# A change to a kernel

A Trainium2 kernel in raw Bass. Each change is traced through the code before it is run; then its result is given, and at the end why.

## The inputs

The reference program's inputs, by name, type and shape:

~~~text
L0_attn_data: float32 [2, 512, 512]
L0_attn_weight: float32 [512, 512]
L0_attn_mask: int32 [512, 512]
L0_ffn_w_gate: float32 [1376, 512]
L0_ffn_b_gate: float32 [1376]
L0_ffn_w_up: float32 [1376, 512]
L0_ffn_b_up: float32 [1376]
L0_ffn_w_down: float32 [512, 1376]
L0_ffn_b_down: float32 [512]
L1_attn_Wqkv: float32 [512, 384]
L1_attn_bqkv: float32 [384]
L1_attn_Wo: float32 [128, 512]
L1_attn_bo: float32 [512]
L1_ffn_w_gate: float32 [1376, 512]
L1_ffn_w_up: float32 [1376, 512]
L1_ffn_w_down: float32 [512, 1376]
~~~

## The kernel

This version passes the check below. Parts that the changes do not touch are left out, as marked.

~~~python
from contextlib import ExitStack
import concourse.bass as bass
from concourse import mybir
P = 128
D = 512
KC = D // P
SEQ = 512
TT = SEQ // P
NSTREAM = 2
INTER = 1376
NI = -(-INTER // P)
BLK = 32
EPS = 1e-5
QSCALE = 128.0
ATT_SCALE = 1.0 / float(P) ** 0.5
NPASS = 2 * NSTREAM
ALU = mybir.AluOpType
ACT = mybir.ActivationFunctionType
F32 = mybir.dt.float32
F32R = mybir.dt.float32r
BF16 = mybir.dt.bfloat16
I16 = mybir.dt.int16
I32 = mybir.dt.int32
AX = mybir.AxisListType.X
def build_two_layers(nc, x_in, w_mix, mask, ffn_gu, ffn_d, b_gate, b_up, b_down, w_qkv, b_qk, b_v,
                     w_o, b_o, identity, block_ones, out):
    with ExitStack() as ctx:
        def sb(name, shape, dt=F32):
            return ctx.enter_context(nc.sbuf_tensor(name, shape, dt))
        def sem(name):
            return ctx.enter_context(nc.semaphore(name))
# ... lines 32 to 42 left out
        g_hi = sb("g_hi", [P, 2, SEQ], F32R)
        g_lo = sb("g_lo", [P, 2, SEQ], F32R)
        z = sb("z", [P, TT, D])
        y = sb("y", [P, TT, D])
        mag = sb("mag", [P, SEQ])
        sgn = sb("sgn", [P, SEQ], BF16)
        rnd = sb("rnd", [P, SEQ], I16)
        over = sb("over", [P, SEQ], BF16)
        floor = sb("floor", [P, SEQ], BF16)
        signed = sb("signed", [P, SEQ], BF16)
        stage = sb("stage", [P, KC, D])
        maskb = sb("maskb", [P, KC, D], I32)
        wide_hi = sb("wide_hi", [P, KC, D], F32R)
        wide_lo = sb("wide_lo", [P, KC, D], F32R)
# ... lines 57 to 60 left out
        qkv = sb("qkv", [P, 3, SEQ])
        qkv_hi = sb("qkv_hi", [P, 3, SEQ], F32R)
        qkv_lo = sb("qkv_lo", [P, 3, SEQ], F32R)
        prob = sb("prob", [P, 2, SEQ])
        out_mag = y
        out_sgn = prob[:].rearrange("p a b -> p (a b)").bitcast(BF16).rearrange("p (t b) -> p t b", t=TT)
        ident = sb("ident", [P, P])
        ones_blk = sb("ones_blk", [P, P])
        blk_rows = sb("blk_rows", [P, KC * D // BLK])
# ... lines 70 to 76 left out
        stats = sb("stats", [P, 2, TT, 6])
        mv = sb("mv", [P, 2, TT, 2])
        var_eps = sb("var_eps", [P, 2, TT])
        rstd = sb("rstd", [P, 2, TT])
        neg_mr = sb("neg_mr", [P, TT])
        minus_half = sb("minus_half", [P, TT])
        row_max = sb("row_max", [P, 2])
        neg_max = sb("neg_max", [P, 2])
        row_sum = sb("row_sum", [P, 2])
        inv_sum = sb("inv_sum", [P, 2])
        acc = ctx.enter_context(nc.psum_tensor("acc", [P, TT, D], F32))
        ring = ctx.enter_context(nc.psum_tensor("ring", [P, 4, 512], F32))
        x_loaded = [sem(f"x_loaded{t}") for t in range(NSTREAM * TT)]
# ... lines 90 to 94 left out
        in_stats, in_aggr, in_var, in_rstd = map(sem, ["in_stats", "in_aggr", "in_var", "in_rstd"])
        y_ready, transposed, xT_hi_ready, xT_lo_ready = map(
            sem, ["y_ready", "transposed", "xT_hi_ready", "xT_lo_ready"])
        acc_ready, z_ready, mag_ready, sgn_ready, out_mag_ready, out_sgn_ready, out_stats, out_aggr, out_var, out_rstd, out_nmr, u_ready, x_updated = map(
            sem, ["acc_ready", "z_ready", "mag_ready", "sgn_ready", "out_mag_ready", "out_sgn_ready", "out_stats", "out_aggr", "out_var", "out_rstd",
                  "out_nmr", "u_ready", "x_updated"])
        blk_summed, blk_spread, keep_ready, mix_hi_ready, mix_lo_ready = map(
            sem, ["blk_summed", "blk_spread", "keep_ready", "mix_hi_ready", "mix_lo_ready"])
        masked = [sem(f"masked{k}") for k in range(KC)]
        wgu_hi_ready, wgu_lo_ready, wd_hi_ready, wd_lo_ready = map(
            sem, ["wgu_hi_ready", "wgu_lo_ready", "wd_hi_ready", "wd_lo_ready"])
        gate_ready, up_ready, down_done, silu_done, prod_ready, g_hi_ready, g_ready, trunc_step = map(
            sem, ["gate_ready", "up_ready", "down_done", "silu_done", "prod_ready", "g_hi_ready",
                  "g_ready", "trunc_step"])
# ... lines 109 to 111 left out
        scored, maxed, max_scaled, exp_done, sum_inverted, prob_ready = map(
            sem, ["scored", "maxed", "max_scaled", "exp_done", "sum_inverted", "prob_ready"])
        prob_transposed, pT_hi_ready, pT_lo_ready = map(
            sem, ["prob_transposed", "pT_hi_ready", "pT_lo_ready"])
        mixed, oT_hi_ready, oT_lo_ready = map(sem, ["mixed", "oT_hi_ready", "oT_lo_ready"])
        half_set = sem("half_set")
        def f32(ap):
            return ap.bitcast(F32)
        def pass_bank(p):
            return (2 * NI * p) % 4
        def bank(r):
            return ring[:, r % 4, :]
        def tok(t):
            return slice(t * P, (t + 1) * P)
        def wait_acc_free(eng, n, t):
            if 1 <= n <= 2:
                eng.wait_ge(u_ready, 4 * (n - 1) + t + 1)
            elif 3 <= n <= 6:
                eng.wait_ge(z_ready, 4 * (n - 3) + t + 1)
            elif n == 7:
                eng.wait_ge(out_mag_ready, t + 1)
        def mask_weights(eng, k):
            return eng.tensor_tensor(f32(maskb[:, k]).rearrange("p (b c) -> p b c", c=BLK),
                                     stage[:, k].rearrange("p (b c) -> p b c", c=BLK),
                                     keep[:, k].unsqueeze(2).broadcast_to([P, D // BLK, BLK]), ALU.mult)
        def wait_down(eng, p, i, off=0):
            if i == 1 and p > 0:
                eng.wait_ge(acc_ready, 4 * (p + 1 if p <= NSTREAM else p + 3) + TT)
            elif i >= 2 or p > 0:
                eng.wait_ge(down_done, off + ((NI - 1) * p + max(i - 1, 0)))
        n_out = [1, 2, 5, 6]
        n_in = [3, 4, 7, None]
        block = ctx.enter_context(nc.Block())
        @block.sync
        def _(sp):
# ... lines 147 to 184 left out
                for i in range(NI - 3, NI):
                    load(i)
            for t in range(NSTREAM * TT):
                sp.wait_ge(x_updated, 3 * NSTREAM * TT + t + 1)
                sp.dma_start(out[t], x[:, t]).then_inc(stored, 16)
            sp.wait_ge(stored, 16 * NSTREAM * TT)
        @block.gpsimd
        def _(pool):
            G = nc.gpsimd
            G.memset(minus_half[:], -0.5).then_inc(half_set, 1)
            pool.wait_ge(half_set, 1)
            def before(n):
                pool.wait_ge(in_var, n + 1)
                G.tensor_tensor(rstd[:, 0], var_eps[:, 0], minus_half[:], ALU.pow).then_inc(in_rstd, 1)
            def after(n):
                pool.wait_ge(out_var, n + 1)
                G.tensor_tensor(rstd[:, 1], var_eps[:, 1], minus_half[:], ALU.pow).then_inc(out_rstd, 1)
# ... lines 202 to 209 left out
            def tile(g, par, ahead=True):
                if ahead:
                    split_gu_lo(g + 2, par)
                split_d_lo(g, par)
            def ffn(p):
                g0, last = NI * p, p == NPASS - 1
                if not last:
                    after(n_out[p])
                for i in range(3):
                    tile(g0 + i, (g0 + i) % 2)
                    if i == 1 and not last:
                        before(n_in[p])
                if last:
                    after(n_out[p])
                if p == 0:
                    pool.wait_ge(attw_hi_ready, 1)
                    G.tensor_tensor(wqkv_lo[:].rearrange("p k m -> p (k m)"), stage[:, 0:3].rearrange("p a b -> p (a b)"),
                                    f32(wqkv_hi[:].rearrange("p k m -> p (k m)")), ALU.subtract).then_inc(attw_lo_ready, 1)
                    pool.wait_ge(attw_hi_ready, 2)
                    G.tensor_tensor(wo_lo[:], stage[:, 3], f32(wo_hi[:]), ALU.subtract).then_inc(attw_lo_ready, 1)
                with pool.Fori(0, (NI - 3) // 2 - last) as j:
                    for h in (3, 4):
                        tile(2 * j + (g0 + h), (g0 + h) % 2)
                if last:
                    for i in (NI - 2, NI - 1):
                        tile(g0 + i, (g0 + i) % 2, ahead=False)
            def attention(s):
                n = 3 + s
                after(n)
                for t in range(TT):
                    pool.wait_ge(u_ready, 4 * n + t + 1)
                    x_t = x[:, 4 * (n % 2) + t]
                    G.tensor_tensor(x_t, x_t, z[:, t], ALU.add).then_inc(x_updated, 1)
                before(n + 2)
            before(0)
            for k in range(KC // 2, KC):
                pool.wait_ge(keep_ready, 1)
                pool.wait_ge(mix_loaded, 16)
                mask_weights(G, k).then_inc(masked[k], 1)
            before(1)
            for g in range(2):
                split_gu_lo(g, g)
            after(0)
# ... lines 253 to 256 left out
            attention(1)
            ffn(2)
            ffn(3)
            for t in range(TT):
                pool.wait_ge(out_var, 8 + t)
                G.tensor_tensor(rstd[:, 1, t:t + 1], var_eps[:, 1, t:t + 1], minus_half[:, 0:1], ALU.pow).then_inc(out_rstd, 1)
        @block.scalar
        def _(act):
            def split_gu_hi(g, par):
                act.wait_ge(gu_loaded[par], (g // 2 + 1) * 16 if isinstance(g, int) else g * 8 + (16 - 8 * par))
                src = raw_gu[:, par].rearrange("p (a b) -> p a b", a=2)
                nc.scalar.copy(wgu_hi[:, par].rearrange("p a k m -> p a (k m)"), src).then_inc(wgu_hi_ready, 1)
            def split_d_hi(g, par):
                act.wait_ge(d_loaded[par], (g // 2 + 1) * 16 if isinstance(g, int) else g * 8 + (16 - 8 * par))
                nc.scalar.copy(wd_hi[:, par], raw_d[:, par]).then_inc(wd_hi_ready, 1)
            def xT_hi_tiles(n, r):
                s = n % 2
                for t in range(TT):
                    act.wait_ge(transposed, 4 * n + t + 1)
                    nc.scalar.copy(xT_hi[:, s, :, tok(t)],
                                   bank(r + t).rearrange("p (k m) -> p k m", k=KC)).then_inc(xT_hi_ready, 1)
            def normalise(n, tiles=range(TT)):
                for t in tiles:
                    act.wait_ge(out_nmr, n + 1 + (t if n == 7 else 0))
                    src = acc if n < 2 else z
                    if n < 2 and n > 0:
                        act.wait_ge(x_updated, 4 * (n - 1) + t + 1)
                    nc.scalar.activation(z[:, t], src[:, t], ACT.Identity, bias=neg_mr[:, t:t + 1],
                                         scale=rstd[:, 1, t:t + 1]).then_inc(u_ready, 1)
            def magnitudes(n, tiles=range(TT)):
                for t in tiles:
                    act.wait_ge(acc_ready, 4 * n + t + 1)
                    if n == 6:
                        act.wait_ge(transposed, 4 * 8)
                    else:
                        act.wait_ge(z_ready, 4 * (6 - 2) + t + 1)
                    nc.scalar.activation(out_sgn[:, t], acc[:, t], ACT.Sign).then_inc(out_sgn_ready, 1)
                    nc.scalar.activation(out_mag[:, t], acc[:, t], ACT.Abs, scale=QSCALE).then_inc(out_mag_ready, 1)
            def tile(p, i, par, b, first=False, ahead=True, j=None):
                layer, down_wait = p // NSTREAM, (p, i, 0 if j is None else 2 * j)
                g = NI * p + i
                if j is not None:
# ... lines 299 to 344 left out
            def attention(s):
# ... lines 346 to 353 left out
                def exp(t):
                    m = 4 * s + t
                    act.wait_ge(max_scaled, m + 1)
                    if m >= 2:
                        act.wait_ge(prob_transposed, m - 1)
                    nc.scalar.activation(prob[:, m % 2], acc[:, t], ACT.Exp, bias=neg_max[:, m % 2:m % 2 + 1],
                                         scale=ATT_SCALE, accum_out=row_sum[:, m % 2:m % 2 + 1]).then_inc(exp_done, 1)
                def pT_hi(t):
                    act.wait_ge(prob_transposed, 4 * s + t + 1)
                    nc.scalar.copy(wide_hi[:, :, tok(t)],
                                   bank(r + 3 + t).rearrange("p (k m) -> p k m", k=KC)).then_inc(pT_hi_ready, 1)
                def oT_hi(h):
                    act.wait_ge(mixed, 2 * s + h + 1)
                    c = slice(h * SEQ // 2, (h + 1) * SEQ // 2)
                    nc.scalar.copy(qkv_hi[:, 0, c], bank(r + 3)[:, c]).then_inc(oT_hi_ready, 1)
                normalise(3 + s, (0, 1))
                exp(0)
                exp(1)
                normalise(3 + s, (2, 3))
                pT_hi(0)
                exp(2)
                act.wait_ge(v_full, s + 1)
                nc.scalar.copy(qkv_hi[:, 2], qkv[:, 2]).then_inc(v_hi_ready, 1)
                pT_hi(1)
                exp(3)
                pT_hi(2)
                oT_hi(0)
                pT_hi(3)
                oT_hi(1)
                xT_hi_tiles(5 + s, r)
            xT_hi_tiles(0, 0)
            for k in range(KC):
                act.wait_ge(masked[k], 1)
                nc.scalar.copy(wide_hi[:, k], f32(maskb[:, k])).then_inc(mix_hi_ready, 1)
            xT_hi_tiles(1, 0)
            for g in range(2):
                split_gu_hi(g, g)
            normalise(0)
            xT_hi_tiles(2, 0)
            act.wait_ge(bias_loaded, 16 * 6)
            ffn(0)
            ffn(1)
# ... lines 396 to 402 left out
        def _(dve):
            V = nc.vector
            def stats_before(n):
                s = n % 2
                for t in range(TT):
                    if n < 2:
                        dve.wait_ge(x_loaded[4 * s + t], 16)
                    else:
                        dve.wait_ge(x_updated, 4 * (n - 2) + t + 1)
                    V.bn_stats(stats[:, 0, t], x[:, 4 * s + t]).then_inc(in_stats, 1)
                for t in range(TT):
                    dve.wait_ge(in_stats, 4 * n + t + 1)
                    V.bn_aggr(mv[:, 0, t], stats[:, 0, t]).then_inc(in_aggr, 1)
                dve.wait_ge(in_aggr, 4 * n + TT)
                V.tensor_scalar(var_eps[:, 0], mv[:, 0, :, 1], EPS, None, ALU.add).then_inc(in_var, 1)
            def scale_before(n):
                dve.wait_ge(in_rstd, n + 1)
                for t in range(TT):
                    if n >= 1:
                        dve.wait_ge(transposed, 4 * (n - 1) + t + 1)
                    V.tensor_scalar(y[:, t], x[:, 4 * (n % 2) + t], mv[:, 0, t, 0:1], rstd[:, 0, t:t + 1],
                                    ALU.subtract, ALU.mult).then_inc(y_ready, 1)
            def xT_low(n, r):
                s = n % 2
                for t in range(TT):
                    dve.wait_ge(xT_hi_ready, 4 * n + t + 1)
                    V.tensor_tensor(xT_lo[:, s, :, tok(t)], bank(r + t).rearrange("p (k m) -> p k m", k=KC),
                                    f32(xT_hi[:, s, :, tok(t)]), ALU.subtract).then_inc(xT_lo_ready, 1)
            def truncate(mag_ap, sgn_ap, dst, count, done, wait_sgn, dst_free=None):
                V.tensor_scalar(rnd[:], mag_ap, 128.0, None, ALU.min).then_inc(trunc_step, 1)
                dve.wait_ge(trunc_step, count + 1)
                V.tensor_tensor(over[:], mag_ap, rnd[:], ALU.is_lt).then_inc(trunc_step, 1)
                dve.wait_ge(trunc_step, count + 2)
                V.tensor_tensor(floor[:], rnd[:], over[:], ALU.subtract).then_inc(trunc_step, 1)
                dve.wait_ge(trunc_step, count + 3)
                wait_sgn()
                V.tensor_tensor(signed[:], floor[:], sgn_ap, ALU.mult).then_inc(trunc_step, 1)
                dve.wait_ge(trunc_step, count + 4)
                if dst_free is not None:
                    dst_free()
                V.tensor_scalar(dst, signed[:], 127.0, None, ALU.min).then_inc(done, 1)
            def truncate_result(n, t):
                dve.wait_ge(out_mag_ready, 4 * (n - 6) + t + 1)
                if n == 7:
                    dve.wait_ge(x_updated, 4 * 6 + t + 1)
                truncate(out_mag[:, t], out_sgn[:, t], z[:, t], trunc_count(n, t), z_ready,
                         lambda: dve.wait_ge(out_sgn_ready, 4 * (n - 6) + t + 1))
            def result_stats(n, t):
                if n >= 2:
                    dve.wait_ge(z_ready, 4 * (n - 2) + t + 1)
                    src = z
                else:
                    dve.wait_ge(acc_ready, 4 * n + t + 1)
                    src = acc
                V.bn_stats(stats[:, 1, t], src[:, t]).then_inc(out_stats, 1)
                return src
            def variances(n):
                for t in range(TT):
                    dve.wait_ge(out_stats, 4 * n + t + 1)
                    V.bn_aggr(mv[:, 1, t], stats[:, 1, t]).then_inc(out_aggr, 1)
                dve.wait_ge(out_aggr, 4 * n + TT)
# ... lines 464 to 472 left out
            def shift_after(n):
                dve.wait_ge(out_rstd, n + 1)
                V.scalar_tensor_tensor(out=neg_mr[:], in0=mv[:, 1, :, 0], scalar=-1.0, in1=rstd[:, 1],
                                       op0=ALU.mult, op1=ALU.mult).then_inc(out_nmr, 1)
            def shift_last(t):
                dve.wait_ge(out_rstd, 8 + t)
                V.scalar_tensor_tensor(out=neg_mr[:, t:t + 1], in0=mv[:, 1, t, 0:1], scalar=-1.0, in1=rstd[:, 1, t:t + 1],
                                       op0=ALU.mult, op1=ALU.mult).then_inc(out_nmr, 1)
            def residual(n, tiles=range(TT)):
                s = n % 2
                for t in tiles:
                    dve.wait_ge(u_ready, 4 * n + t + 1)
                    V.tensor_tensor(x[:, 4 * s + t], x[:, 4 * s + t], z[:, t], ALU.add).then_inc(x_updated, 1)
            def trunc_count(n, t):
                if n == 7:
                    return 4 * (2 * NI + TT + t)
                return 4 * (NI + t + (1 if t >= 2 else 0))
            def pass_trunc_count(p, i):
                if p == 2:
                    return 4 * i
                return 4 * (NI + i + (TT if i >= 1 else 2))
            def tile(p, i, par, b, first=False, truncs=0, j=None):
                layer, down_wait = p // NSTREAM, (p, i, 0 if j is None else 2 * j)
                g = NI * p + i
                if j is not None:
                    i, g = 2 * j + i, 2 * j + g
                dve.wait_ge(silu_done, g + 1)
                dve.wait_ge(up_ready, g + 1)
                if layer == 0:
                    if not first:
                        dve.wait_ge(g_ready, g - 1)
                    V.scalar_tensor_tensor(out=prod[:, par], in0=bank(b + 1), scalar=bu[:, bass.ds(i, 1)],
                                           in1=sil[:, par], op0=ALU.add, op1=ALU.mult).then_inc(prod_ready, 1)
                else:
                    dve.wait_ge(g_ready, g - 1)
                    V.tensor_tensor(prod[:, par], bank(b + 1), sil[:, par], ALU.mult).then_inc(prod_ready, 1)
                if layer == 0:
                    dve.wait_ge(g_hi_ready, g + 1)
                    V.tensor_tensor(g_lo[:, par], prod[:, par], f32(g_hi[:, par]), ALU.subtract).then_inc(g_ready, 1)
                else:
                    dve.wait_ge(mag_ready, g - (NSTREAM * NI - 1))
                    truncate(mag[:], sgn[:], g_hi[:, par], truncs, g_ready,
                             lambda: dve.wait_ge(sgn_ready, g - (NSTREAM * NI - 1)),
                             lambda: wait_down(dve, *down_wait))
            def ffn(p):
                g0, last = NI * p, p == NPASS - 1
                r0 = pass_bank(p)
                def one(i):
                    tile(p, i, (g0 + i) % 2, r0 + 2 * i, first=p == 0 and i < 2,
                         truncs=pass_trunc_count(p, i) if p >= 2 else 0)
                if last:
                    truncate_result(6, 0)
                    truncate_result(6, 1)
                    one(0)
                    truncate_result(6, 2)
                    truncate_result(6, 3)
                    one(1)
                    for t in range(TT):
                        result_stats(6, t)
# ... lines 532 to 553 left out
            def attention(s):
                r, c = pass_bank(2), 3 + s
                def softmax_max(t):
                    m = 4 * s + t
                    q = slice(m % 2, m % 2 + 1)
                    dve.wait_ge(scored, m + 1)
                    V.reduce_max(row_max[:, q], acc[:, t], AX).then_inc(maxed, 1)
                    dve.wait_ge(maxed, m + 1)
                    if m >= 2:
                        dve.wait_ge(exp_done, m - 1)
                    V.tensor_scalar(neg_max[:, q], row_max[:, q], -ATT_SCALE, None, ALU.mult).then_inc(max_scaled, 1)
                def softmax_scale(t):
                    m = 4 * s + t
                    q = slice(m % 2, m % 2 + 1)
                    dve.wait_ge(exp_done, m + 1)
                    V.reciprocal(inv_sum[:, q], row_sum[:, q]).then_inc(sum_inverted, 1)
                    dve.wait_ge(sum_inverted, m + 1)
                    V.tensor_scalar(prob[:, m % 2], prob[:, m % 2], inv_sum[:, q], None, ALU.mult).then_inc(prob_ready, 1)
                def pT_low(t):
                    dve.wait_ge(pT_hi_ready, 4 * s + t + 1)
                    V.tensor_tensor(wide_lo[:, :, tok(t)], bank(r + 3 + t).rearrange("p (k m) -> p k m", k=KC),
                                    f32(wide_hi[:, :, tok(t)]), ALU.subtract).then_inc(pT_lo_ready, 1)
                def oT_low(h):
                    dve.wait_ge(oT_hi_ready, 2 * s + h + 1)
                    q = slice(h * SEQ // 2, (h + 1) * SEQ // 2)
                    V.tensor_tensor(qkv_lo[:, 0, q], bank(r + 3)[:, q], f32(qkv_hi[:, 0, q]),
                                    ALU.subtract).then_inc(oT_lo_ready, 1)
# ... lines 581 to 585 left out
                softmax_max(0)
                softmax_max(1)
                softmax_scale(0)
                dve.wait_ge(v_prod, s + 1)
                V.tensor_tensor(qkv[:, 2].rearrange("p (t d) -> p t d", t=TT),
                                bank(r + 2).rearrange("p (t d) -> p t d", t=TT),
                                bv[:].unsqueeze(1).broadcast_to([P, TT, P]), ALU.add).then_inc(v_full, 1)
                softmax_max(2)
                softmax_scale(1)
                pT_low(0)
                softmax_max(3)
                softmax_scale(2)
                dve.wait_ge(v_hi_ready, s + 1)
                V.tensor_tensor(qkv_lo[:, 2], qkv[:, 2], f32(qkv_hi[:, 2]), ALU.subtract).then_inc(v_lo_ready, 1)
                pT_low(1)
                softmax_scale(3)
                pT_low(2)
                stats_before(c + 2)
                oT_low(0)
                pT_low(3)
                scale_before(c + 2)
                oT_low(1)
                xT_low(c + 2, r)
            stats_before(0)
            scale_before(0)
            dve.wait_ge(mask_loaded, 16)
            V.reduce_sum(blk_rows[:], maskb[:].rearrange("p k (b c) -> p (k b) c", c=BLK), AX).then_inc(blk_summed, 1)
            dve.wait_ge(blk_spread, 1)
            V.tensor_scalar(keep[:].rearrange("p k b -> p (k b)"), acc[:, 0, 0:KC * D // BLK], 0.0, None,
                            ALU.is_gt).then_inc(keep_ready, 1)
            dve.wait_ge(keep_ready, 1)
            dve.wait_ge(mix_loaded, 16)
            for k in range(KC // 2):
                mask_weights(V, k).then_inc(masked[k], 1)
            xT_low(0, 0)
            for k in range(KC):
                dve.wait_ge(mix_hi_ready, k + 1)
                V.tensor_tensor(wide_lo[:, k], f32(maskb[:, k]), f32(wide_hi[:, k]), ALU.subtract).then_inc(mix_lo_ready, 1)
            stats_before(1)
            scale_before(1)
            xT_low(1, 0)
# ... lines 627 to 636 left out
            attention(1)
            ffn(2)
            ffn(3)
            for t in range(TT):
                truncate_result(7, t)
                result_stats(7, t)
                dve.wait_ge(out_stats, 4 * 7 + t + 1)
                V.bn_aggr(mv[:, 1, t], stats[:, 1, t]).then_inc(out_aggr, 1)
                dve.wait_ge(out_aggr, 4 * 7 + t + 1)
                V.tensor_scalar(var_eps[:, 1, t:t + 1], mv[:, 1, t, 1:2], EPS, None, ALU.add).then_inc(out_var, 1)
                if t >= 1:
                    shift_last(t - 1)
                if t >= 2:
                    residual(7, (t - 2,))
            shift_last(TT - 1)
            residual(7, (TT - 2, TT - 1))
        @block.tensor
        def _(pe):
            def product(dst, w, m, start, stop):
                terms = [(a, b) for a, b in ((w[0], m[0]), (w[0], m[1]), (w[1], m[0])) if a is not None and b is not None]
                for q, (a, b) in enumerate(terms):
# ... lines 658 to 668 left out
            def linear(n, w_hi, w_lo, before_last=None):
                s = n % 2
                for k in range(KC):
                    if n == 0:
                        pe.wait_ge(mix_lo_ready, k + 1)
                    if k == KC - 1 and before_last is not None:
                        before_last()
                    for t in range(TT):
# ... lines 677 to 704 left out
            def ffn(p):
                s, g0, layer = p % NSTREAM, NI * p, p // NSTREAM
                n = (2 if layer == 0 else 6) + s
                r0 = pass_bank(p)
                def gu(i, j=0, used=True):
                    gate_up(s, 2 * j + (g0 + i) if not isinstance(j, int) else g0 + i, (g0 + i) % 2, r0 + 2 * i, used)
                def dn(i, j=0, **kw):
                    down(layer, n, 2 * j + (g0 + i) if not isinstance(j, int) else g0 + i, (g0 + i) % 2, **kw)
                pe.wait_ge(xT_lo_ready, 4 * n + TT)
                gu(0, used=False)
                gu(1, used=False)
                gu(2)
                dn(0, start=True)
                with pe.Fori(0, (NI - 3) // 2) as j:
                    for h in range(2):
                        gu(3 + h, j)
                        dn(1 + h, j)
                dn(NI - 2)
                if n_in[p] is not None:
                    def free(t):
                        g = g0 + NI - 2 + t // 2
                        pe.wait_ge(silu_done if t % 2 == 0 else prod_ready, g + 1)
                    transposes(n_in[p], r0 + 2 * NI, free)
                dn(NI - 1, stop=True)
            def attention(s):
# ... lines 730 to 735 left out
                def prob_transpose(t):
                    m = 4 * s + t
                    pe.wait_ge(prob_ready, m + 1)
                    for k in range(KC):
                        ins = nc.tensor.transpose(bank(r + 3 + t)[:, tok(k)], prob[:, m % 2, tok(k)], ident[:])
                    ins.then_inc(prob_transposed, 1)
                def mix(h):
                    q = slice(h * SEQ // 2, (h + 1) * SEQ // 2)
# ... lines 744 to 798 left out
def kernel(L0_attn_data, L0_attn_weight, L0_attn_mask, L0_ffn_w_gate, L0_ffn_b_gate, L0_ffn_w_up, L0_ffn_b_up,
# ... lines 800 to 838 left out
    args = [nc.dram_tensor(k, a.shape, mybir.dt.from_np(a.dtype), kind="ExternalInput").ap()
            for k, a in arrays.items()]
    args.append(nc.dram_tensor("out_dram", (NSTREAM * TT, P, D), F32, kind="ExternalOutput").ap())
# ... lines 842 to 845 left out
~~~

## The check

Each version is built for the chip and then run in the instruction-level simulator with its race detector on. The run must end, and the outputs must be finite and agree with the reference within bounds. A version can fail by a data race, a semaphore race, a deadlock, NaN or inf, wrong values, a read of memory that it has not written, or a refusal by the build. The simulator fills memory that was never written with NaN and refuses most reads of bytes that still belong to an earlier tile.

## Change 1, to the kernel above

~~~diff
--- before.py
+++ after.py
@@ -46,10 +46,10 @@
         y = sb("y", [P, TT, D])
         mag = sb("mag", [P, SEQ])
         sgn = sb("sgn", [P, SEQ], BF16)
-        rnd = sb("rnd", [P, SEQ], I16)
-        over = sb("over", [P, SEQ], BF16)
-        floor = sb("floor", [P, SEQ], BF16)
-        signed = sb("signed", [P, SEQ], BF16)
+        rnd = sb("rnd", [P, 2, SEQ], I16)
+        over = sb("over", [P, 2, SEQ], BF16)
+        floor = sb("floor", [P, 2, SEQ], BF16)
+        signed = sb("signed", [P, 2, SEQ], BF16)
         stage = sb("stage", [P, KC, D])
         maskb = sb("maskb", [P, KC, D], I32)
         wide_hi = sb("wide_hi", [P, KC, D], F32R)
@@ -61,9 +61,9 @@
         qkv = sb("qkv", [P, 3, SEQ])
         qkv_hi = sb("qkv_hi", [P, 3, SEQ], F32R)
         qkv_lo = sb("qkv_lo", [P, 3, SEQ], F32R)
-        prob = sb("prob", [P, 2, SEQ])
+        prob = sb("prob", [P, TT, SEQ])
         out_mag = y
-        out_sgn = prob[:].rearrange("p a b -> p (a b)").bitcast(BF16).rearrange("p (t b) -> p t b", t=TT)
+        out_sgn = prob[:].rearrange("p a b -> p (a b)").bitcast(BF16).rearrange("p (t b) -> p t b", t=TT)[:, :, 0:SEQ]
         ident = sb("ident", [P, P])
         ones_blk = sb("ones_blk", [P, P])
         blk_rows = sb("blk_rows", [P, KC * D // BLK])
@@ -79,11 +79,12 @@
         var_eps = sb("var_eps", [P, 2, TT])
         rstd = sb("rstd", [P, 2, TT])
         neg_mr = sb("neg_mr", [P, TT])
+        neg_mr0 = sb("neg_mr0", [P, TT])
         minus_half = sb("minus_half", [P, TT])
-        row_max = sb("row_max", [P, 2])
-        neg_max = sb("neg_max", [P, 2])
-        row_sum = sb("row_sum", [P, 2])
-        inv_sum = sb("inv_sum", [P, 2])
+        row_max = sb("row_max", [P, TT])
+        neg_max = sb("neg_max", [P, TT])
+        row_sum = sb("row_sum", [P, TT])
+        inv_sum = sb("inv_sum", [P, TT])
         acc = ctx.enter_context(nc.psum_tensor("acc", [P, TT, D], F32))
         ring = ctx.enter_context(nc.psum_tensor("ring", [P, 4, 512], F32))
         x_loaded = [sem(f"x_loaded{t}") for t in range(NSTREAM * TT)]
@@ -98,8 +99,9 @@
         acc_ready, z_ready, mag_ready, sgn_ready, out_mag_ready, out_sgn_ready, out_stats, out_aggr, out_var, out_rstd, out_nmr, u_ready, x_updated = map(
             sem, ["acc_ready", "z_ready", "mag_ready", "sgn_ready", "out_mag_ready", "out_sgn_ready", "out_stats", "out_aggr", "out_var", "out_rstd",
                   "out_nmr", "u_ready", "x_updated"])
-        blk_summed, blk_spread, keep_ready, mix_hi_ready, mix_lo_ready = map(
-            sem, ["blk_summed", "blk_spread", "keep_ready", "mix_hi_ready", "mix_lo_ready"])
+        blk_summed, blk_spread, keep_ready, mix_hi_ready = map(
+            sem, ["blk_summed", "blk_spread", "keep_ready", "mix_hi_ready"])
+        mix_lo_ready = [sem(f"mix_lo_ready{k}") for k in range(KC)]
         masked = [sem(f"masked{k}") for k in range(KC)]
         wgu_hi_ready, wgu_lo_ready, wd_hi_ready, wd_lo_ready = map(
             sem, ["wgu_hi_ready", "wgu_lo_ready", "wd_hi_ready", "wd_lo_ready"])
@@ -114,7 +116,7 @@
         prob_transposed, pT_hi_ready, pT_lo_ready = map(
             sem, ["prob_transposed", "pT_hi_ready", "pT_lo_ready"])
         mixed, oT_hi_ready, oT_lo_ready = map(sem, ["mixed", "oT_hi_ready", "oT_lo_ready"])
-        half_set = sem("half_set")
+        half_set, nmr0_ready, x_updated_last = map(sem, ["half_set", "nmr0_ready", "x_updated_last"])
         def f32(ap):
             return ap.bitcast(F32)
         def pass_bank(p):
@@ -124,12 +126,10 @@
         def tok(t):
             return slice(t * P, (t + 1) * P)
         def wait_acc_free(eng, n, t):
-            if 1 <= n <= 2:
-                eng.wait_ge(u_ready, 4 * (n - 1) + t + 1)
-            elif 3 <= n <= 6:
-                eng.wait_ge(z_ready, 4 * (n - 3) + t + 1)
+            if 1 <= n <= 6:
+                eng.wait_ge(z_ready, 4 * (n - 1) + t + 1)
             elif n == 7:
-                eng.wait_ge(out_mag_ready, t + 1)
+                eng.wait_ge(out_sgn_ready, t // 2 + 1)
         def mask_weights(eng, k):
             return eng.tensor_tensor(f32(maskb[:, k]).rearrange("p (b c) -> p b c", c=BLK),
                                      stage[:, k].rearrange("p (b c) -> p b c", c=BLK),
@@ -185,7 +185,10 @@
                 for i in range(NI - 3, NI):
                     load(i)
             for t in range(NSTREAM * TT):
-                sp.wait_ge(x_updated, 3 * NSTREAM * TT + t + 1)
+                if TT <= t < TT + 2:
+                    sp.wait_ge(x_updated_last, t - TT + 1)
+                else:
+                    sp.wait_ge(x_updated, 3 * NSTREAM * TT + t + 1 - (2 if t >= TT else 0))
                 sp.dma_start(out[t], x[:, t]).then_inc(stored, 16)
             sp.wait_ge(stored, 16 * NSTREAM * TT)
         @block.gpsimd
@@ -217,10 +220,10 @@
                     after(n_out[p])
                 for i in range(3):
                     tile(g0 + i, (g0 + i) % 2)
-                    if i == 1 and not last:
-                        before(n_in[p])
                 if last:
                     after(n_out[p])
+                else:
+                    before(n_in[p])
                 if p == 0:
                     pool.wait_ge(attw_hi_ready, 1)
                     G.tensor_tensor(wqkv_lo[:].rearrange("p k m -> p (k m)"), stage[:, 0:3].rearrange("p a b -> p (a b)"),
@@ -246,6 +249,9 @@
                 pool.wait_ge(keep_ready, 1)
                 pool.wait_ge(mix_loaded, 16)
                 mask_weights(G, k).then_inc(masked[k], 1)
+            for k in range(KC // 2, KC):
+                pool.wait_ge(mix_hi_ready, k + 1)
+                G.tensor_tensor(wide_lo[:, k], f32(maskb[:, k]), f32(wide_hi[:, k]), ALU.subtract).then_inc(mix_lo_ready[k], 1)
             before(1)
             for g in range(2):
                 split_gu_lo(g, g)
@@ -257,9 +263,13 @@
             attention(1)
             ffn(2)
             ffn(3)
-            for t in range(TT):
-                pool.wait_ge(out_var, 8 + t)
-                G.tensor_tensor(rstd[:, 1, t:t + 1], var_eps[:, 1, t:t + 1], minus_half[:, 0:1], ALU.pow).then_inc(out_rstd, 1)
+            for h in range(2):
+                pool.wait_ge(out_var, 8 + h)
+                q = slice(2 * h, 2 * h + 2)
+                G.tensor_tensor(rstd[:, 1, q], var_eps[:, 1, q], minus_half[:, q], ALU.pow).then_inc(out_rstd, 1)
+            for t in range(2):
+                pool.wait_ge(u_ready, 4 * 7 + t + 1)
+                G.tensor_tensor(x[:, TT + t], x[:, TT + t], z[:, t], ALU.add).then_inc(x_updated_last, 1)
         @block.scalar
         def _(act):
             def split_gu_hi(g, par):
@@ -269,29 +279,33 @@
             def split_d_hi(g, par):
                 act.wait_ge(d_loaded[par], (g // 2 + 1) * 16 if isinstance(g, int) else g * 8 + (16 - 8 * par))
                 nc.scalar.copy(wd_hi[:, par], raw_d[:, par]).then_inc(wd_hi_ready, 1)
-            def xT_hi_tiles(n, r):
+            def xT_hi_tiles(n, r, tiles=range(TT)):
                 s = n % 2
-                for t in range(TT):
+                for t in tiles:
                     act.wait_ge(transposed, 4 * n + t + 1)
                     nc.scalar.copy(xT_hi[:, s, :, tok(t)],
                                    bank(r + t).rearrange("p (k m) -> p k m", k=KC)).then_inc(xT_hi_ready, 1)
+            def copy_result(n):
+                for t in range(TT):
+                    act.wait_ge(acc_ready, 4 * n + t + 1)
+                    if n >= 1:
+                        act.wait_ge(x_updated, 4 * (n - 1) + t + 1)
+                    nc.scalar.copy(z[:, t], acc[:, t]).then_inc(z_ready, 1)
             def normalise(n, tiles=range(TT)):
                 for t in tiles:
-                    act.wait_ge(out_nmr, n + 1 + (t if n == 7 else 0))
-                    src = acc if n < 2 else z
-                    if n < 2 and n > 0:
-                        act.wait_ge(x_updated, 4 * (n - 1) + t + 1)
-                    nc.scalar.activation(z[:, t], src[:, t], ACT.Identity, bias=neg_mr[:, t:t + 1],
+                    act.wait_ge(out_nmr, n + 1 + (t // 2 if n == 7 else 0))
+                    nc.scalar.activation(z[:, t], z[:, t], ACT.Identity, bias=neg_mr[:, t:t + 1],
                                          scale=rstd[:, 1, t:t + 1]).then_inc(u_ready, 1)
-            def magnitudes(n, tiles=range(TT)):
-                for t in tiles:
-                    act.wait_ge(acc_ready, 4 * n + t + 1)
+            def magnitudes(n):
+                for h in range(2):
+                    q = slice(2 * h, 2 * h + 2)
+                    act.wait_ge(acc_ready, 4 * n + 2 * h + 2)
                     if n == 6:
                         act.wait_ge(transposed, 4 * 8)
                     else:
-                        act.wait_ge(z_ready, 4 * (6 - 2) + t + 1)
-                    nc.scalar.activation(out_sgn[:, t], acc[:, t], ACT.Sign).then_inc(out_sgn_ready, 1)
-                    nc.scalar.activation(out_mag[:, t], acc[:, t], ACT.Abs, scale=QSCALE).then_inc(out_mag_ready, 1)
+                        act.wait_ge(z_ready, 4 * 6 + 2 * h + 2)
+                    nc.scalar.activation(out_mag[:, q], acc[:, q], ACT.Abs, scale=QSCALE).then_inc(out_mag_ready, 1)
+                    nc.scalar.activation(out_sgn[:, q], acc[:, q], ACT.Sign).then_inc(out_sgn_ready, 1)
             def tile(p, i, par, b, first=False, ahead=True, j=None):
                 layer, down_wait = p // NSTREAM, (p, i, 0 if j is None else 2 * j)
                 g = NI * p + i
@@ -354,10 +368,10 @@
                 def exp(t):
                     m = 4 * s + t
                     act.wait_ge(max_scaled, m + 1)
-                    if m >= 2:
-                        act.wait_ge(prob_transposed, m - 1)
-                    nc.scalar.activation(prob[:, m % 2], acc[:, t], ACT.Exp, bias=neg_max[:, m % 2:m % 2 + 1],
-                                         scale=ATT_SCALE, accum_out=row_sum[:, m % 2:m % 2 + 1]).then_inc(exp_done, 1)
+                    if s:
+                        act.wait_ge(prob_transposed, m - TT + 1)
+                    nc.scalar.activation(prob[:, t], acc[:, t], ACT.Exp, bias=neg_max[:, t:t + 1],
+                                         scale=ATT_SCALE, accum_out=row_sum[:, t:t + 1]).then_inc(exp_done, 1)
                 def pT_hi(t):
                     act.wait_ge(prob_transposed, 4 * s + t + 1)
                     nc.scalar.copy(wide_hi[:, :, tok(t)],
@@ -369,26 +383,32 @@
                 normalise(3 + s, (0, 1))
                 exp(0)
                 exp(1)
-                normalise(3 + s, (2, 3))
+                exp(2)
+                exp(3)
                 pT_hi(0)
-                exp(2)
                 act.wait_ge(v_full, s + 1)
                 nc.scalar.copy(qkv_hi[:, 2], qkv[:, 2]).then_inc(v_hi_ready, 1)
                 pT_hi(1)
-                exp(3)
+                normalise(3 + s, (2, 3))
                 pT_hi(2)
                 oT_hi(0)
                 pT_hi(3)
                 oT_hi(1)
                 xT_hi_tiles(5 + s, r)
-            xT_hi_tiles(0, 0)
+            act.wait_ge(nmr0_ready, 1)
+            for t in range(TT):
+                nc.scalar.activation(y[:, t], x[:, t], ACT.Identity, bias=neg_mr0[:, t:t + 1],
+                                     scale=rstd[:, 0, t:t + 1]).then_inc(y_ready, 1)
             for k in range(KC):
+                xT_hi_tiles(0, 0, (k,))
                 act.wait_ge(masked[k], 1)
                 nc.scalar.copy(wide_hi[:, k], f32(maskb[:, k])).then_inc(mix_hi_ready, 1)
             xT_hi_tiles(1, 0)
+            copy_result(0)
             for g in range(2):
                 split_gu_hi(g, g)
             normalise(0)
+            copy_result(1)
             xT_hi_tiles(2, 0)
             act.wait_ge(bias_loaded, 16 * 6)
             ffn(0)
@@ -422,40 +442,36 @@
                         dve.wait_ge(transposed, 4 * (n - 1) + t + 1)
                     V.tensor_scalar(y[:, t], x[:, 4 * (n % 2) + t], mv[:, 0, t, 0:1], rstd[:, 0, t:t + 1],
                                     ALU.subtract, ALU.mult).then_inc(y_ready, 1)
-            def xT_low(n, r):
+            def xT_low(n, r, tiles=range(TT)):
                 s = n % 2
-                for t in range(TT):
+                for t in tiles:
                     dve.wait_ge(xT_hi_ready, 4 * n + t + 1)
                     V.tensor_tensor(xT_lo[:, s, :, tok(t)], bank(r + t).rearrange("p (k m) -> p k m", k=KC),
                                     f32(xT_hi[:, s, :, tok(t)]), ALU.subtract).then_inc(xT_lo_ready, 1)
-            def truncate(mag_ap, sgn_ap, dst, count, done, wait_sgn, dst_free=None):
-                V.tensor_scalar(rnd[:], mag_ap, 128.0, None, ALU.min).then_inc(trunc_step, 1)
+            def truncate(mag_ap, sgn_ap, dst, u, count, done, wait_sgn, dst_free):
+                V.tensor_scalar(rnd[:, u], mag_ap, 128.0, None, ALU.min).then_inc(trunc_step, 1)
                 dve.wait_ge(trunc_step, count + 1)
-                V.tensor_tensor(over[:], mag_ap, rnd[:], ALU.is_lt).then_inc(trunc_step, 1)
+                V.tensor_tensor(over[:, u], mag_ap, rnd[:, u], ALU.is_lt).then_inc(trunc_step, 1)
                 dve.wait_ge(trunc_step, count + 2)
-                V.tensor_tensor(floor[:], rnd[:], over[:], ALU.subtract).then_inc(trunc_step, 1)
+                V.tensor_tensor(floor[:, u], rnd[:, u], over[:, u], ALU.subtract).then_inc(trunc_step, 1)
                 dve.wait_ge(trunc_step, count + 3)
                 wait_sgn()
-                V.tensor_tensor(signed[:], floor[:], sgn_ap, ALU.mult).then_inc(trunc_step, 1)
+                V.tensor_tensor(signed[:, u], floor[:, u], sgn_ap, ALU.mult).then_inc(trunc_step, 1)
                 dve.wait_ge(trunc_step, count + 4)
-                if dst_free is not None:
-                    dst_free()
-                V.tensor_scalar(dst, signed[:], 127.0, None, ALU.min).then_inc(done, 1)
-            def truncate_result(n, t):
-                dve.wait_ge(out_mag_ready, 4 * (n - 6) + t + 1)
-                if n == 7:
-                    dve.wait_ge(x_updated, 4 * 6 + t + 1)
-                truncate(out_mag[:, t], out_sgn[:, t], z[:, t], trunc_count(n, t), z_ready,
-                         lambda: dve.wait_ge(out_sgn_ready, 4 * (n - 6) + t + 1))
+                dst_free()
+                V.tensor_scalar(dst, signed[:, u], 127.0, None, ALU.min).then_inc(*done)
+            def truncate_result(n, h):
+                q = slice(2 * h, 2 * h + 2)
+                m = 2 * (n - 6) + h + 1
+                def z_free():
+                    if n == 7:
+                        dve.wait_ge(x_updated, 4 * 6 + 2 * h + 2)
+                dve.wait_ge(out_mag_ready, m)
+                truncate(out_mag[:, q], out_sgn[:, q], z[:, q], slice(0, 2), trunc_count(n, h), (z_ready, 2),
+                         lambda: dve.wait_ge(out_sgn_ready, m), z_free)
             def result_stats(n, t):
-                if n >= 2:
-                    dve.wait_ge(z_ready, 4 * (n - 2) + t + 1)
-                    src = z
-                else:
-                    dve.wait_ge(acc_ready, 4 * n + t + 1)
-                    src = acc
-                V.bn_stats(stats[:, 1, t], src[:, t]).then_inc(out_stats, 1)
-                return src
+                dve.wait_ge(z_ready, 4 * n + t + 1)
+                V.bn_stats(stats[:, 1, t], z[:, t]).then_inc(out_stats, 1)
             def variances(n):
                 for t in range(TT):
                     dve.wait_ge(out_stats, 4 * n + t + 1)
@@ -474,23 +490,15 @@
                 dve.wait_ge(out_rstd, n + 1)
                 V.scalar_tensor_tensor(out=neg_mr[:], in0=mv[:, 1, :, 0], scalar=-1.0, in1=rstd[:, 1],
                                        op0=ALU.mult, op1=ALU.mult).then_inc(out_nmr, 1)
-            def shift_last(t):
-                dve.wait_ge(out_rstd, 8 + t)
-                V.scalar_tensor_tensor(out=neg_mr[:, t:t + 1], in0=mv[:, 1, t, 0:1], scalar=-1.0, in1=rstd[:, 1, t:t + 1],
-                                       op0=ALU.mult, op1=ALU.mult).then_inc(out_nmr, 1)
             def residual(n, tiles=range(TT)):
                 s = n % 2
                 for t in tiles:
                     dve.wait_ge(u_ready, 4 * n + t + 1)
                     V.tensor_tensor(x[:, 4 * s + t], x[:, 4 * s + t], z[:, t], ALU.add).then_inc(x_updated, 1)
-            def trunc_count(n, t):
-                if n == 7:
-                    return 4 * (2 * NI + TT + t)
-                return 4 * (NI + t + (1 if t >= 2 else 0))
+            def trunc_count(n, h):
+                return 4 * (2 * NI + 2 + h) if n == 7 else 4 * (NI + 2 * h)
             def pass_trunc_count(p, i):
-                if p == 2:
-                    return 4 * i
-                return 4 * (NI + i + (TT if i >= 1 else 2))
+                return 4 * i if p == 2 else 4 * (NI + i + (2 if i >= 1 else 1))
             def tile(p, i, par, b, first=False, truncs=0, j=None):
                 layer, down_wait = p // NSTREAM, (p, i, 0 if j is None else 2 * j)
                 g = NI * p + i
@@ -511,7 +519,7 @@
                     V.tensor_tensor(g_lo[:, par], prod[:, par], f32(g_hi[:, par]), ALU.subtract).then_inc(g_ready, 1)
                 else:
                     dve.wait_ge(mag_ready, g - (NSTREAM * NI - 1))
-                    truncate(mag[:], sgn[:], g_hi[:, par], truncs, g_ready,
+                    truncate(mag[:], sgn[:], g_hi[:, par], 0, truncs, (g_ready, 1),
                              lambda: dve.wait_ge(sgn_ready, g - (NSTREAM * NI - 1)),
                              lambda: wait_down(dve, *down_wait))
             def ffn(p):
@@ -522,10 +530,8 @@
                          truncs=pass_trunc_count(p, i) if p >= 2 else 0)
                 if last:
                     truncate_result(6, 0)
+                    one(0)
                     truncate_result(6, 1)
-                    one(0)
-                    truncate_result(6, 2)
-                    truncate_result(6, 3)
                     one(1)
                     for t in range(TT):
                         result_stats(6, t)
@@ -555,20 +561,18 @@
                 r, c = pass_bank(2), 3 + s
                 def softmax_max(t):
                     m = 4 * s + t
-                    q = slice(m % 2, m % 2 + 1)
+                    q = slice(t, t + 1)
                     dve.wait_ge(scored, m + 1)
                     V.reduce_max(row_max[:, q], acc[:, t], AX).then_inc(maxed, 1)
                     dve.wait_ge(maxed, m + 1)
-                    if m >= 2:
-                        dve.wait_ge(exp_done, m - 1)
                     V.tensor_scalar(neg_max[:, q], row_max[:, q], -ATT_SCALE, None, ALU.mult).then_inc(max_scaled, 1)
                 def softmax_scale(t):
                     m = 4 * s + t
-                    q = slice(m % 2, m % 2 + 1)
+                    q = slice(t, t + 1)
                     dve.wait_ge(exp_done, m + 1)
                     V.reciprocal(inv_sum[:, q], row_sum[:, q]).then_inc(sum_inverted, 1)
                     dve.wait_ge(sum_inverted, m + 1)
-                    V.tensor_scalar(prob[:, m % 2], prob[:, m % 2], inv_sum[:, q], None, ALU.mult).then_inc(prob_ready, 1)
+                    V.tensor_scalar(prob[:, t], prob[:, t], inv_sum[:, q], None, ALU.mult).then_inc(prob_ready, 1)
                 def pT_low(t):
                     dve.wait_ge(pT_hi_ready, 4 * s + t + 1)
                     V.tensor_tensor(wide_lo[:, :, tok(t)], bank(r + 3 + t).rearrange("p (k m) -> p k m", k=KC),
@@ -586,19 +590,19 @@
                 softmax_max(0)
                 softmax_max(1)
                 softmax_scale(0)
+                softmax_max(2)
+                softmax_scale(1)
+                softmax_max(3)
+                softmax_scale(2)
                 dve.wait_ge(v_prod, s + 1)
                 V.tensor_tensor(qkv[:, 2].rearrange("p (t d) -> p t d", t=TT),
                                 bank(r + 2).rearrange("p (t d) -> p t d", t=TT),
                                 bv[:].unsqueeze(1).broadcast_to([P, TT, P]), ALU.add).then_inc(v_full, 1)
-                softmax_max(2)
-                softmax_scale(1)
+                softmax_scale(3)
                 pT_low(0)
-                softmax_max(3)
-                softmax_scale(2)
                 dve.wait_ge(v_hi_ready, s + 1)
                 V.tensor_tensor(qkv_lo[:, 2], qkv[:, 2], f32(qkv_hi[:, 2]), ALU.subtract).then_inc(v_lo_ready, 1)
                 pT_low(1)
-                softmax_scale(3)
                 pT_low(2)
                 stats_before(c + 2)
                 oT_low(0)
@@ -607,7 +611,9 @@
                 oT_low(1)
                 xT_low(c + 2, r)
             stats_before(0)
-            scale_before(0)
+            dve.wait_ge(in_rstd, 1)
+            V.scalar_tensor_tensor(out=neg_mr0[:], in0=mv[:, 0, :, 0], scalar=-1.0, in1=rstd[:, 0],
+                                   op0=ALU.mult, op1=ALU.mult).then_inc(nmr0_ready, 1)
             dve.wait_ge(mask_loaded, 16)
             V.reduce_sum(blk_rows[:], maskb[:].rearrange("p k (b c) -> p (k b) c", c=BLK), AX).then_inc(blk_summed, 1)
             dve.wait_ge(blk_spread, 1)
@@ -617,10 +623,12 @@
             dve.wait_ge(mix_loaded, 16)
             for k in range(KC // 2):
                 mask_weights(V, k).then_inc(masked[k], 1)
-            xT_low(0, 0)
-            for k in range(KC):
+            xT_low(0, 0, (0,))
+            for k in range(KC // 2):
                 dve.wait_ge(mix_hi_ready, k + 1)
-                V.tensor_tensor(wide_lo[:, k], f32(maskb[:, k]), f32(wide_hi[:, k]), ALU.subtract).then_inc(mix_lo_ready, 1)
+                V.tensor_tensor(wide_lo[:, k], f32(maskb[:, k]), f32(wide_hi[:, k]), ALU.subtract).then_inc(mix_lo_ready[k], 1)
+                xT_low(0, 0, (k + 1,))
+            xT_low(0, 0, (3,))
             stats_before(1)
             scale_before(1)
             xT_low(1, 0)
@@ -637,19 +645,25 @@
             attention(1)
             ffn(2)
             ffn(3)
-            for t in range(TT):
-                truncate_result(7, t)
-                result_stats(7, t)
-                dve.wait_ge(out_stats, 4 * 7 + t + 1)
-                V.bn_aggr(mv[:, 1, t], stats[:, 1, t]).then_inc(out_aggr, 1)
-                dve.wait_ge(out_aggr, 4 * 7 + t + 1)
-                V.tensor_scalar(var_eps[:, 1, t:t + 1], mv[:, 1, t, 1:2], EPS, None, ALU.add).then_inc(out_var, 1)
-                if t >= 1:
-                    shift_last(t - 1)
-                if t >= 2:
-                    residual(7, (t - 2,))
-            shift_last(TT - 1)
-            residual(7, (TT - 2, TT - 1))
+            def shift_last(h):
+                q = slice(2 * h, 2 * h + 2)
+                dve.wait_ge(out_rstd, 8 + h)
+                V.scalar_tensor_tensor(out=neg_mr[:, q], in0=mv[:, 1, q, 0], scalar=-1.0, in1=rstd[:, 1, q],
+                                       op0=ALU.mult, op1=ALU.mult).then_inc(out_nmr, 1)
+            for h in range(2):
+                truncate_result(7, h)
+                if h == 1:
+                    shift_last(0)
+                for t in (2 * h, 2 * h + 1):
+                    result_stats(7, t)
+                for t in (2 * h, 2 * h + 1):
+                    dve.wait_ge(out_stats, 4 * 7 + t + 1)
+                    V.bn_aggr(mv[:, 1, t], stats[:, 1, t]).then_inc(out_aggr, 1)
+                dve.wait_ge(out_aggr, 4 * 7 + 2 * h + 2)
+                V.tensor_scalar(var_eps[:, 1, 2 * h:2 * h + 2], mv[:, 1, 2 * h:2 * h + 2, 1], EPS, None,
+                                ALU.add).then_inc(out_var, 1)
+            shift_last(1)
+            residual(7, (2, 3))
         @block.tensor
         def _(pe):
             def product(dst, w, m, start, stop):
@@ -670,7 +684,7 @@
                 s = n % 2
                 for k in range(KC):
                     if n == 0:
-                        pe.wait_ge(mix_lo_ready, k + 1)
+                        pe.wait_ge(mix_lo_ready[k], 1)
                     if k == KC - 1 and before_last is not None:
                         before_last()
                     for t in range(TT):
@@ -737,7 +751,7 @@
                     m = 4 * s + t
                     pe.wait_ge(prob_ready, m + 1)
                     for k in range(KC):
-                        ins = nc.tensor.transpose(bank(r + 3 + t)[:, tok(k)], prob[:, m % 2, tok(k)], ident[:])
+                        ins = nc.tensor.transpose(bank(r + 3 + t)[:, tok(k)], prob[:, t, tok(k)], ident[:])
                     ins.then_inc(prob_transposed, 1)
                 def mix(h):
                     q = slice(h * SEQ // 2, (h + 1) * SEQ // 2)
~~~

### Trace

1. Hunks in order.
- `rnd/over/floor/signed` become [P,2,512]; `prob` becomes [P,4,512]; `out_sgn` is a strided view; `neg_mr0` is new; the row statistics are 4 wide.
- `mix_lo_ready` is one semaphore per k; `nmr0_ready` and `x_updated_last` are new.
- `wait_acc_free`: new `z_ready` offsets; n=7 waits on `out_sgn_ready`.
- SP store waits are split.
- Pool: `before` moves after tile 2; `wide_lo[:,2:4]`, paired `rstd`, two final adds.
- ACT: `copy_result`, in-place `normalise`, paired `magnitudes`, `exp` per t, attention reordered, first `y` computed here.
- DVE: paired `truncate`, new counts, `exp_done` wait removed, attention, start and tail reordered.
- PE: `mix_lo_ready[k]`, `prob[:, t]`.

2. Start. ACT waits `nmr0_ready`, which follows `in_rstd` 1 and `x_loaded`, so `x`, `rstd[:,0]` and `neg_mr0` are written first. x·rstd − mean·rstd equals the old (x − mean)·rstd. Can `before(1)` overwrite `rstd[:,0]` under ACT? It waits `in_var` 2, raised after `xT_low(0,0,(3,))`, which waits `xT_hi_ready` 4, issued behind the four activations on ACT's queue; the Trainium skill, "PSUM — Partial Sum Buffer", gives that queue as strict FIFO, and only earlier reads are at stake. A cycle? ACT at k needs `transposed` k+1 and `masked[k]`; DVE issues masks 0,1 and Pool masks 2,3 before either waits on `mix_hi_ready`. None forms. `mix_lo_ready[k]` has one incrementer each, and its wait also covers `wide_hi[:,k]`. Whether Pool may write F32R: the Trainium skill does not say; the operands are all SBUF.

3. `z_ready`. `copy_result(0)` gives 1..4, `copy_result(1)` 5..8, evacuate (left out) n=2..5 gives 9..24, then 26, 28, 30, 32. `wait_acc_free` n=1 waits 1..4, n=3 waits 9..12, n=6 waits 21..24: always the copy-out of result n−1. `result_stats(6,0)` waits 25, met only by the step to 26. Result 2 cannot be counted before 8, since its matmuls wait 5..8. The step of 2 is unusual: the Trainium skill, "Trainium Kernel Development and Optimization", says compute semaphores go up by 1, without naming a refusal. This stays an open build risk.

4. `copy_result` and `normalise`. `normalise(0)` reads `z` after `out_nmr` 1, which descends from `result_stats` waiting `z_ready`; the same-engine read-after-write is thus semaphore ordered. The removed `x_updated` wait reappears in `copy_result(1)`: values 1..4, from `residual(0)`, needing `normalise(0)`, which precedes it on ACT. DVE no longer reads `acc` for n<2, which removes a second PSUM reader.

5. `trunc_step`. Pass 2 ends at 4·11=44. Pass 3: `trunc_count(6,0)`=44, `one(0)`=4·12=48, `trunc_count(6,1)`=4·13=52, `one(1)`=4·14=56, `one(10)`=4·23=92, ending at 96. `trunc_count(7,0)`=4·24=96, (7,1)=100. Every count meets its predecessor.

6. `magnitudes`. `prob` holds 2048 f32 = 4096 bf16, rows of 1024, first 512 used: `out_sgn[:, q]` is [P,2,512], matching `floor[:, 0:2]`. `acc[:, q]` spans two banks, 1024 elements; the Trainium skill, "Advanced Engine Details and Errata", allows one instruction to read several banks. `acc_ready` 26, 28, 30, 32 cover both tiles. PE's n=7 start waits `out_sgn_ready` 1,1,2,2; Sign is now issued after Abs, so the later reader carries the signal. For n=7 the overwrite of `out_mag/out_sgn` waits `z_ready` 26, 28, the ends of `truncate_result(6,h)`. Is `z` free for n=6, where `z_free` is empty? `transposed` 32 follows `stats_before(7)`, which waits `x_updated` 21..24, the adds that last read `z`. The call sites of `magnitudes` are left out.

7. Tail. `out_var` reaches 7 after n=0..6, then 8 and 9; Pool waits 8, 9; `shift_last` waits `out_rstd` 8, 9; `normalise(7,t)` waits `out_nmr` 8,8,9,9. `rstd[:,1,0:2]` and `neg_mr[:,0:2]` are rewritten after `x_updated` 26, i.e. after `normalise(6)` tiles 0,1; the second half after 28. `x_updated` is 28 after n=6, and `residual(7,(2,3))` gives 29, 30. SP: t=0..3 wait 25..28; t=4,5 wait `x_updated_last` 1,2; t=6 waits 24+7−2=29, t=7 waits 30. Pool's adds wait `u_ready` 29, 30 and touch `x[:,4]`, `x[:,5]`, disjoint from DVE's `x[:,6]`, `x[:,7]`.

8. Softmax buffers. With `exp_done` removed from `softmax_max`, can s=1 overwrite `neg_max[:,t]` under `exp(t)` of s=0? DVE passed `dve.wait_ge(exp_done, m + 1)` in `softmax_scale(t)` of s=0 earlier in its program. `exp(t)` at s=1 waits `prob_transposed` t+1 (m=4 gives 1, m=7 gives 4), which follows `prob_ready` and the reciprocal, freeing `prob[:,t]` and `row_sum[:,t]`.

9. Ring banks. r=`pass_bank(2)`=44%4=0; `prob_transpose(t)` writes banks 3, 0, 1, 2. Bank 2 holds V until the DVE add. `prob_transpose(3)` waits `prob_ready` 4s+4, from `softmax_scale(3)`, placed after that add, with `dve.wait_ge(sum_inverted, m + 1)` on a later DVE instruction in between. Formerly `v_hi_ready` also lay on this path; now DVE's FIFO order carries it, and the guarded access is a read that has ended. What banks 0 and 1 hold beforehand is set in lines left out.

10. Attention cycles. ACT now needs `scored` 4 before `pT_hi(0)`. `prob_transpose` waits only `prob_ready`, and values 1, 2 come before `softmax_max(3)`. In the unchanged PE program score 3 cannot depend on `pT_low(1)`, since `softmax_max(3)` preceded it. A dependence on `v_full` or `pT_low(0)` would lie in lines left out. `normalise(3+s,(2,3))` precedes `pT_hi(2)`, so `stats_before(c+2)` after `pT_low(2)` receives its `x_updated`.

11. Pool `before(n_in[p])` after tile 2. A cycle needs DVE's `scale_before` ahead of work that `tile(g0+2)` depends on; its place in `ffn` and the waits of `split_gu_lo`, `split_d_lo` are left out. The printed consumer, `transposes(n_in[p], ...)`, sits at the end of the pass.

12. Space grows by 4×1024+4096 bytes plus 48 per partition; the total cannot be formed from the printed lines.

13. No printed line yields a fault: all counts agree and each new read has a writer. Open risks, by the order met: the build (increment of 2, SBUF room), then a cycle through the moved `before`. The riskiest new access is PE's write to bank 2 in `prob_transpose(3)`, closed by `pe.wait_ge(prob_ready, m + 1)` with `softmax_scale(3)` behind the V add. The version is expected to pass.

Verdict before the run: it passes the check (chance of passing: 64 in 100).

### Result

The version passed the check.

## Why change 1 passed

A near version failed with a data race:

~~~text
PsumBankConflict: PSUM bank conflict (core 0): DVE READ(acc) and the earlier Activation READ(acc) both use PSUM bank 0, partitions 0-31, and nothing orders them: the earlier instruction is Activation instruction #17 and engine DVE is only synchronized with Activation instructions through #16.
Prior Instruction I-635 : ACT TensorCopy wait:S[acc_ready]>=1 out=[dt.float32@z_set:[[2048, 128], [1, 512]]] in=[dt.float32@acc_set:[[2048, 128], [1, 512]]]  update:S[z_ready]++1
Current Instruction I-1360 : DVE BNStats wait:S[acc_ready]>=1 out=[dt.float32@stats_set+24:[[48, 128], [1, 6]]] in=[dt.float32@acc_set:[[2048, 128], [1, 512]]]  update:S[out_stats]++1
~~~

From that version to this one:

~~~diff
--- before.py
+++ after.py
@@ -129,6 +129,4 @@
             if 1 <= n <= 6:
                 eng.wait_ge(z_ready, 4 * (n - 1) + t + 1)
-            if 1 <= n <= 2:
-                eng.wait_ge(out_stats, 4 * (n - 1) + t + 1)
             elif n == 7:
                 eng.wait_ge(out_sgn_ready, t // 2 + 1)
@@ -473,7 +471,6 @@
                          lambda: dve.wait_ge(out_sgn_ready, m), z_free)
             def result_stats(n, t):
-                src = z if n >= 2 else acc
-                dve.wait_ge(*((z_ready if n >= 2 else acc_ready), 4 * n + t + 1))
-                V.bn_stats(stats[:, 1, t], src[:, t]).then_inc(out_stats, 1)
+                dve.wait_ge(z_ready, 4 * n + t + 1)
+                V.bn_stats(stats[:, 1, t], z[:, t]).then_inc(out_stats, 1)
             def variances(n):
                 for t in range(TT):
~~~

The exposed place is the new `copy_result`, in which ACT reads `acc[:, t]` for results 0 and 1 after `acc_ready`. In the old kernel DVE's `bn_stats` also read `acc` for n<2. There ACT's read in `normalise` came after `out_nmr`, which descends from those statistics, so the two readers were ordered.

The near version added the ACT copy but kept `src = z if n >= 2 else acc`. I-635 (ACT copy) and I-1360 (DVE BNStats) both waited only `acc_ready>=1` and read bank 0, partitions 0-31, with nothing between them.

The rule is in the message and in the Trainium skill, "PSUM — Partial Sum Buffer": two engines may not access the same bank and quadrant at once, and two reads count.

This version closes it with `dve.wait_ge(z_ready, 4 * n + t + 1)` and `bn_stats` on `z[:, t]`. ACT is then the only printed reader of those results in `acc`. For n=1,2 the wait on `z_ready` 1..4 and 5..8 in `wait_acc_free` is enough for PE, so the `out_stats` wait could go.

The pass is a simulator result; the chip was not run.

The trace in hindsight. The forecast was right. Steps 3 and 4 decided it: the `z_ready` counts 1..8, and DVE's read moved from `acc` to `z`. Step 4 gave that one line and did not state the read-against-read bank rule. Step 13 ranked bank 2 in `prob_transpose(3)` as riskiest, while the near run failed on bank 0 of `acc`. The result settles the increment of 2, Pool's F32R write, SBUF room and the moved `before`, for build and simulator only. Steps 3 (evacuate giving 9..24), 6 (`magnitudes` call sites), 9, 10 and 11 rested on left-out lines.

To carry over. When a change adds a PSUM reader on a second engine, such as an ACT copy-out, list every other reader of that bank. Check that a semaphore orders the two, or that one now reads the SBUF copy; waiting on the same producer semaphore does not order two readers.
